# A change to a kernel

A Trainium2 kernel in raw Bass. Each change is traced through the code before it is run; then its result is given, and at the end why.

## The inputs

From the reference program:

~~~python
kernel_name = 'mk_cond_seq_d2_seqx_r4_5f8fd4'
~~~

The reference program's inputs, by name, type and shape:

~~~text
x: float32 [128, 64, 256]
cond_1024: float32 [128, 256]
mask_BxS_bk1: bool [128, 64]
L0_cond_qkv_w: float32 [768, 256]
L0_cond_qkv_b: float32 [768]
L0_cond_proj_w: float32 [256, 256]
L0_cond_proj_b: float32 [256]
L0_cond_fc1_w: float32 [1024, 256]
L0_cond_fc1_b: float32 [1024]
L0_cond_fc2_w: float32 [256, 1024]
L0_cond_fc2_b: float32 [256]
L0_cond_ada_w: float32 [1536, 256]
L0_cond_ada_b: float32 [1536]
L1_cond_W_ada: float32 [256, 256]
L1_cond_b_ada: float32 [256]
L1_cond_ln1_g: float32 [256]
L1_cond_ln1_b: float32 [256]
L1_cond_Wqkv: float32 [3072, 256]
L1_cond_qn_g: float32 [64]
L1_cond_qn_b: float32 [64]
L1_cond_kn_g: float32 [64]
L1_cond_kn_b: float32 [64]
L1_cond_Wout: float32 [256, 1024]
L1_cond_mlp_g: float32 [256]
L1_cond_mlp_b: float32 [256]
L1_cond_Wgate: float32 [8, 256]
L1_cond_fc1s: float32 [8, 1024, 256]
L1_cond_b1s: float32 [8, 1024]
L1_cond_fc2s: float32 [8, 256, 1024]
L1_cond_b2s: float32 [8, 256]
~~~

## The kernel

This version passes the check below. Parts that the changes do not touch are left out, as marked.

~~~python
import numpy as np
import concourse.bass as bass
from concourse import mybir
from contextlib import ExitStack
F32 = mybir.dt.float32
BF16 = mybir.dt.bfloat16
I32 = mybir.dt.int32
U32 = mybir.dt.uint32
U8 = mybir.dt.uint8
F32R = mybir.dt.float32r
ALU = mybir.AluOpType
ACT = mybir.ActivationFunctionType
AX = mybir.AxisListType.X
P = 128
B, S, D = 128, 64, 256
TOK = B * S
NT = TOK // P
DC = D // P
H = 16
HD0 = D // H
HD1 = 64
QK1 = 2 * H * HD1
V1 = H * HD1
MLP = 4 * D
MC = MLP // P
GT = 4
GTOK = GT * P
NG = NT // GT
WQK = QK1 // NG
E = 8
CAP = TOK // E
SH = CAP // P
EPS0, EPS1 = 1e-6, 1e-5
SCALE0, SCALE1 = HD0 ** -0.5, HD1 ** -0.5
HIDE = -1e30
HIGH = -4096
NOSLOT = 4096.0
C_ID, C_UP, C_SAME, C_IOTA = 0, P, 2 * P, 3 * P
C_HEAD = 4 * P
C_PICK = C_HEAD + 8
C_P = C_PICK + 8
C_ROW = C_P + 1
C_GROW = C_ROW + 8
BITS = 30
HALF_BITS = BITS // 2
LOW_UNIT = 2.0 ** -HALF_BITS
RADIX = 5
STAGE = 7
C_TRY = C_GROW + 8
C_STEP = C_TRY + 2 * STAGE * RADIX
C_SIGN = C_STEP + 2 * STAGE * RADIX
C_FULL = C_SIGN + RADIX
C_QUAD = C_FULL + RADIX - 1
C_ALL = C_QUAD + 4
# ... lines 55 to 77 left out
def pipeline(eng, step, n, before, after):
    def edge(i):
        step(i, lambda k: 0 <= i + k < n)
    for i in range(-before, after):
        edge(i)
    with eng.Fori(after, n - before) as i:
        step(i, lambda k: True)
    for i in range(n - before, n + after):
        edge(i)
def pipeline_by(by, eng, step, n, before, after):
    def edge(i):
        step(i, lambda k: 0 <= i + k < n, i % by)
    first = after + -after % by
    last = n - before - (n - before - first) % by
    for i in range(-before, first):
        edge(i)
    with eng.Fori(0, (last - first) // by) as turn:
        for phase in range(by):
            step(by * turn + first + phase, lambda k: True, phase)
    for i in range(last, n + after):
        edge(i)
def later(t):
    return not isinstance(t, int) or t > 0
def split_product(tensor, to, w_hi, w_lo, x_hi, x_lo, start, stop):
    tensor.matmul(to, w_lo, x_hi, start=start, stop=False)
    tensor.matmul(to, w_hi, x_lo, start=False, stop=False)
    return tensor.matmul(to, w_hi, x_hi, start=False, stop=stop)
def split_sum(tensor, to, w_hi, w_lo, x_hi, x_lo, start, stop):
    tensor.matmul(to, w_lo, x_hi, start=start, stop=False, skip_group_check=True)
    tensor.matmul(to, w_hi, x_lo, start=False, stop=False, skip_group_check=True)
    return tensor.matmul(to, w_hi, x_hi, start=False, stop=stop, skip_group_check=True)
class Mem:
    def __init__(self, nc, ctx):
        self.nc, self.ctx, self.sems = nc, ctx, []
    def sb(self, name, shape, dt=F32):
        return self.ctx.enter_context(self.nc.sbuf_tensor(name, shape, dt))
    def ps(self, name, cols):
        return self.ctx.enter_context(self.nc.psum_tensor(name, [P, cols], F32))
    def sem(self, name):
        self.sems.append(self.nc.alloc_semaphore(name))
        return self.sems[-1]
    def clear(self):
        self.nc.all_engine_barrier()
        self.nc.clear_and_free_semaphores(self.sems)
        self.nc.all_engine_barrier()
# ... lines 123 to 177 left out
            def _(pool):
                nc.gpsimd.memset(g.vm[:, :, :, :, :], 0.0).then_inc(cleared, 1)
                nc.gpsimd.memset(g.mhalf[:, :], -0.5).then_inc(cleared, 1)
            @block.scalar
            def _(act):
                act.wait_ge(loaded_c, 16)
                nc.scalar.activation(sT[:, :, :], cT[:, :, :], ACT.Silu).then_inc(silu_done, 1)
# ... lines 185 to 230 left out
def attention0_phase(nc, a, g):
    with ExitStack() as ctx:
# ... lines 233 to 246 left out
        PT = m.sb("a0_PT", [P, 2, H // 2, P])
# ... lines 248 to 257 left out
        VB = 4
# ... lines 259 to 266 left out
        with nc.Block() as block:
            @block.sync
            def _(sp):
                AHEAD = 8
                def load_x(t):
                    if later(t):
                        sp.wait_ge(s["x_in"], 16 * t)
                    sp.dma_start(g.X[:, t, :], a["x"][t]).then_inc(s["x_in"], 16)
                def load_gates(t):
                    if later(t):
                        sp.wait_ge(s["p2"], t)
                    for b in range(2):
                        sp.dma_start(gt[b * S:(b + 1) * S, :],
                                     g.gate_dram[bass.ds(2 * t + b, 1), 0:D].to_broadcast([S, D]))\
                            .then_inc(s["gate"], 16)
# ... lines 282 to 292 left out
            def _(act):
                def step(i, has, turn):
                    if has(-5):
                        act.wait_ge(s["proj"], i - 4)
                        if later(i - 5):
                            act.wait_ge(s["p1"], i - 5)
                        nc.scalar.copy(tmp[:, :], b_pj[:, 0:D]).then_inc(s["proj_out"], 1)
                    if has(-2):
                        act.wait_ge(s["shifted"], i - 1)
# ... lines 302 to 351 left out
                    if isinstance(i, int) and i == NT + 2:
                        act.wait_ge(s["w_in"], 32)
                        nc.scalar.copy(g.w1_hi, w1[:, :, :]).then_inc(s["w_hi"], 1)
                    if isinstance(i, int) and i == NT + 3:
                        nc.scalar.copy(g.w2_hi, w2[:, :, :]).then_inc(s["w_hi"], 1)
                pipeline_by(VB, act, step, NT, 1, 6)
                act.wait_ge(s["w_hi"], 2)
# ... lines 359 to 389 left out
            def _(dve):
                def step(i, has, turn):
# ... lines 392 to 423 left out
                    if has(-1):
# ... lines 425 to 427 left out
                        nc.vector.scalar_tensor_tensor(
                            pa, b_s[:, :].rearrange("p (h k) -> p h k", h=H), g.mrow[:, bass.ds(i - 1, 1)],
                            g.hidden[:, i - 1, :].unsqueeze(1).to_broadcast([P, H, S]),
                            ALU.mult, ALU.add).then_inc(s["scored"], 1)
                        dve.wait_ge(s["scored"], i)
                        nc.vector.reduce_max(mx[:, :], pa, AX).then_inc(s["maxed"], 1)
                        dve.wait_ge(s["maxed"], i)
                        nc.vector.tensor_tensor(pa, pa, mx[:, :].unsqueeze(2).to_broadcast([P, H, S]),
                                                ALU.subtract).then_inc(s["shifted"], 1)
                    if isinstance(i, int) and i == NT + 3:
# ... lines 438 to 542 left out
def mlp0_phase(nc, a, g):
    with ExitStack() as ctx:
# ... lines 545 to 554 left out
        RING = 4
        LAG = 2
# ... lines 557 to 571 left out
        with nc.Block() as block:
            @block.sync
            def _(sp):
                sp.dma_start(b1[:, :], a["fc1_0_b"]).then_inc(s["b1"], 16)
                sp.dma_start(b2[:, :], a["fc2_0_row"].to_broadcast([P, D])).then_inc(s["b2"], 16)
                def load_gates(i):
                    if later(i):
                        sp.wait_ge(s["p2"], 2 * i)
                    for b in range(2):
                        rows = g.gate_dram[bass.ds(2 * GT * i, 2 * GT), D:2 * D]\
                            .rearrange("(t b) d -> b t d", b=2)
                        sp.dma_start(gt[b * S:(b + 1) * S, :, :], rows[b:b + 1].to_broadcast([S, GT, D]))\
                            .then_inc(s["gate"], 16)
                def load_w(i):
                    if later(i):
                        sp.wait_ge(s["wsplit"], 2 * i)
                    sp.dma_start(wst[:, :, :], a["qkv1_w"][:, :, bass.ds(WQK * i, WQK)]).then_inc(s["wst"], 16)
                load_gates(0)
                load_w(0)
                for w, n in ((g.wgate, "gate_w"), (g.qn, "qn"), (g.kn, "kn")):
                    sp.dma_start(w, a[n]).then_inc(g.loaded1, 16)
                with sp.Fori(1, NG) as i:
# ... lines 594 to 596 left out
            def _(act):
                def modulate(i, n):
                    for c, b in ((c, b) for c in range(DC) for b in range(2 * GT)):
                        if (c * 2 * GT + b) // 4 != n - 2:
                            continue
                        if c == 0 and b == 0:
                            act.wait_ge(s["xT"], i + 1)
                            if later(i):
                                act.wait_ge(s["h_lo"], i)
                                act.wait_ge(s["h_hi"], i)
                        col = bass.ds(2 * GT * i + b, 1)
                        last = nc.scalar.activation(hT[:, c, b * S:(b + 1) * S], b_x[c][:, b * S:(b + 1) * S],
                                                    ACT.Identity, scale=g.sc_m[:, c, col], bias=g.sh_m[:, c, col])
                        if c == DC - 1 and b == 2 * GT - 1:
                            last.then_inc(s["hT"], 1)
                def step(i, has, turn):
                    for n in range(MC):
                        if has(0):
# ... lines 615 to 625 left out
                            elif later(i):
                                act.wait_ge(s["y"], at - RING + 1)
                            nc.scalar.copy(u_hi[:, n % RING, :], uf[:, n % RING, :]).then_inc(s["u_hi"], 1)
                        if has(1) and 2 <= n < 6:
                            modulate(i + 1, n)
# ... lines 631 to 633 left out
            def _(pool):
                def step(i, has):
                    if has(2):
                        pool.wait_ge(s["eps"], i + 3)
                        nc.gpsimd.tensor_tensor(rstd[:, :], veps[:, :], g.mhalf[:, 0:GT], ALU.pow)\
                            .then_inc(s["rstd"], 1)
                pipeline(pool, step, NG, 2, 1)
            @block.vector
            def _(dve):
                def moments(i):
                    for k in range(GT):
                        nc.vector.bn_stats(st[:, k, :], g.X[:, GT * i + k, :]).then_inc(s["stats"], 1)
                    dve.wait_ge(s["stats"], GT * (i + 1))
                    if later(i):
                        dve.wait_ge(s["xhat"], GT * i)
                    dve.sem_inc(s["held"], 1)
                    for k in range(GT):
                        nc.vector.bn_aggr(mv[:, k, :], st[:, k, :]).then_inc(s["aggr"], 1)
                    dve.wait_ge(s["aggr"], GT * (i + 1))
                    nc.vector.tensor_scalar(veps[:, :], mv[:, :, 1], EPS0, None, ALU.add).then_inc(s["eps"], 1)
                def normal(i):
                    dve.wait_ge(s["rstd"], i + 1)
                    if later(i):
                        dve.wait_ge(s["xT"], i)
                    for k in range(GT):
                        nc.vector.tensor_scalar(xhat[:, k, :], g.X[:, GT * i + k, :], mv[:, k, 0:1], rstd[:, k:k + 1],
                                                ALU.subtract, ALU.mult).then_inc(s["xhat"], 1)
                def split_w(i):
# ... lines 662 to 667 left out
                    dve.wait_ge(s["wmean"], i + 1)
                    nc.vector.tensor_tensor(heads, heads, wmean[:, :, :].unsqueeze(3)
                                            .to_broadcast([P, DC, WQK // HD1, HD1]), ALU.subtract)\
                        .then_inc(s["wcen"], 1)
                    dve.wait_ge(s["wcen"], i + 1)
                    at = bass.ds(WQK * i, WQK)
                    nc.vector.tensor_copy(g.wq_hi[:, :, at], wst[:, :, :]).then_inc(s["wsplit"], 1)
                    dve.wait_ge(s["wsplit"], 2 * i + 1)
                    nc.vector.tensor_tensor(g.wq_lo[:, :, at], wst[:, :, :], g.wq_hi[:, :, at].bitcast(F32),
                                            ALU.subtract).then_inc(s["wsplit"], 1)
                def split_h(i, p):
                    dve.wait_ge(s["hT"], i + 1)
                    if later(i) and later(i - 1):
                        dve.wait_ge(s["u"], MC * (i - 1))
                    nc.vector.tensor_copy(h_hi[:, p, :, :], hT[:, :, :]).then_inc(s["h_hi"], 1)
                    dve.wait_ge(s["h_hi"], i + 1)
                    nc.vector.tensor_tensor(h_lo[:, p, :, :], hT[:, :, :], h_hi[:, p, :, :].bitcast(F32),
                                            ALU.subtract).then_inc(s["h_lo"], 1)
                def add(i, p, q):
                    if q == 0:
                        if not later(i):
                            dve.wait_ge(s["b2"], 16)
                        dve.wait_ge(s["gate"], 32 * (i + 1))
                        dve.wait_ge(s["y"], MC * (i + 1))
                    n = 2 * i + q
                    tiles = bass.ds(GT * i + 2 * q, 2)
                    nc.vector.tensor_tensor(tmp[:, :, :], b_y[p][q][:, :].rearrange("p (k d) -> p k d", k=2),
                                            b2[:, :].unsqueeze(1).to_broadcast([P, 2, D]), ALU.add)\
                        .then_inc(s["p1"], 1)
                    dve.wait_ge(s["p1"], n + 1)
# ... lines 698 to 702 left out
                def low(i, n):
                    at = MC * i + n
                    dve.wait_ge(s["u_hi"], at + 1)
                    nc.vector.tensor_tensor(u_lo[:, n % RING, :], uf[:, n % RING, :],
                                            u_hi[:, n % RING, :].bitcast(F32), ALU.subtract).then_inc(s["u_lo"], 1)
# ... lines 708 to 726 left out
                def transpose_x(i):
                    pe.wait_ge(s["xhat"], GT * (i + 1))
                    if later(i):
                        pe.wait_ge(s["hT"], i)
                    for c in range(DC):
                        for k in range(GT):
                            last = nc.tensor.transpose(b_x[c][:, k * P:(k + 1) * P],
                                                       xhat[:, k, c * P:(c + 1) * P], ident)
                    last.then_inc(s["xT"], 1)
                def up(i, n, p):
                    if n == 0:
                        pe.wait_ge(s["h_lo"], i + 1)
                    if n >= 2:
                        pe.wait_ge(s["gelu"], MC * i + n - 1)
                    elif later(i):
                        pe.wait_ge(s["gelu"], MC * i + n - 1)
                    for kc in range(DC):
                        cols = slice(n * P, (n + 1) * P)
                        last = split_product(nc.tensor, b_u[n % 2][:, :], g.w1_hi[:, kc, cols], g.w1_lo[:, kc, cols],
                                             h_hi[:, p, kc, :], h_lo[:, p, kc, :], kc == 0, kc == DC - 1)
                    last.then_inc(s["u"], 1)
                def down(i, n, p):
                    at = MC * i + n
                    if n == 0 and later(i) and later(i - 1):
                        pe.wait_ge(s["p1"], 2 * (i - 1))
                    pe.wait_ge(s["u_hi"], at + 1)
                    pe.wait_ge(s["u_lo"], at + 1)
                    for k in range(GT):
                        toks = slice(k * P, (k + 1) * P)
                        to = b_y[p][k // 2][:, (k % 2) * D:(k % 2 + 1) * D]
                        last = split_sum(nc.tensor, to, u_hi[:, n % RING, toks], u_lo[:, n % RING, toks],
                                         g.w2_hi[:, n, :], g.w2_lo[:, n, :], n == 0 and k % 2 == 0, n == MC - 1)
                    last.then_inc(s["y"], 1)
                def step(i, has, turn):
                    for n in range(MC):
                        if has(0):
                            up(i, n, turn % 2)
                        if has(1) and n == 1:
                            transpose_x(i + 1)
                        if n >= LAG:
                            if has(0):
                                down(i, n - LAG, turn % 2)
                        elif has(-1):
                            down(i - 1, n - LAG + MC, (turn - 1) % 2)
                pipeline_by(2, pe, step, NG, 2, 1)
        m.clear()
def attention1_phase(nc, a, out, g):
    with ExitStack() as ctx:
# ... lines 775 to 793 left out
        PT = m.sb("a1_PT", [P, H // 2, P])
        o_hi, o_lo = (m.sb("a1_o_" + n, [P, V1], F32R) for n in ("hi", "lo"))
        xs = m.sb("a1_xs", [P, D])
        xsT = m.sb("a1_xsT", [P, DC, P])
        wout = m.sb("a1_wout", [P, H // 2, D])
        b_qk = m.ps("a1_bqk", QK1)
        b_a = m.ps("a1_ba", H * S)
        BK = 512
        b_b = [m.ps(f"a1_bb{n}", BK) for n in range(2)]
        names = ("stats aggr eps rstd xhat xT hT h_hi h_lo qk sq red vq rq qkn qkT q_out k_out v v_out s maxed "
                 "shifted exped summed recip probs pT0 pT1 pT_out o o_hi o_lo proj res xsT xsT_out lg lg_out "
                 "stored wout wv_in wv_hi wv_lo wout_hi wout_lo pe_held").split()
        s = {n: m.sem("a1_" + n) for n in names}
# ... lines 807 to 810 left out
        QG = 4
        with nc.Block() as block:
            @block.sync
            def _(sp):
                def store(t):
                    sp.wait_ge(s["res"], t + 1)
                    sp.dma_start(g.tok_dram[t][:, 0:D], xs[:, :]).then_inc(s["stored"], 16)
                    sp.dma_start(out[t], xs[:, :]).then_inc(s["stored"], 16)
                sp.dma_start(wv, a["qkv1_w"][:, :, QK1:]).then_inc(s["wv_in"], 16)
                sp.dma_start(wout[:, :, :], a["out1_w"]).then_inc(s["wout"], 16)
                with sp.Fori(0, NT) as t:
                    store(t)
                sp.wait_ge(s["stored"], 32 * NT)
            @block.scalar
            def _(act):
                def step(i, has, turn):
                    def exps():
                        act.wait_ge(s["shifted"], i)
                        nc.scalar.activation(pr[:, :, :], pr[:, :, :], ACT.Exp, scale=SCALE1).then_inc(s["exped"], 1)
                    def values_out(n):
                        act.wait_ge(s["v"], 2 * i + n + 1)
                        for b in range(2):
                            nc.scalar.copy(vs[n * S:(n + 1) * S, turn % 2, b, :],
                                           b_a[b * S:(b + 1) * S, n * BK:(n + 1) * BK]).then_inc(s["v_out"], 1)
                    if has(0):
                        for n in range(QG):
                            act.wait_ge(s["qk"], QG * i + n + 1)
                            if later(i):
                                act.wait_ge(s["red"], QG * i + n - QG + 1)
                            nc.scalar.activation(sq[:, n * BK:(n + 1) * BK], b_qk[:, n * BK:(n + 1) * BK],
                                                 ACT.Square).then_inc(s["sq"], 1)
                            if n == 0 and has(-1):
                                exps()
                    elif has(-1):
                        exps()
                    if has(0):
                        values_out(0)
                    if has(-2):
                        act.wait_ge(s["lg"], i - 1)
                        nc.scalar.copy(g.lg[:, :, bass.ds(i - 2, 1)], b_b[1][:, 0:E].unsqueeze(2))\
                            .then_inc(s["lg_out"], 1)
                    if has(-1):
                        for n in range(2):
                            act.wait_ge(s[f"pT{n}"], i)
                            nc.scalar.copy(PT[:, 4 * n:4 * n + 4, :].rearrange("p j q -> p (j q)"), b_b[n][:, :])\
                                .then_inc(s["pT_out"], 1)
                    if has(0):
                        values_out(1)
                    if has(-1):
                        act.wait_ge(s["o"], i)
                        for n in range(2):
                            nc.scalar.copy(o_hi[:, n * BK:(n + 1) * BK], b_b[n][:, :]).then_inc(s["o_hi"], 1)
                    if has(0):
                        act.wait_ge(s["qkT"], i + 1)
                        nc.scalar.activation(qT[:, :, :].rearrange("p j t -> p (j t)"), b_qk[:, 0:V1], ACT.Identity,
                                             bias=g.qn[:, 1:2], scale=g.qn[:, 0:1]).then_inc(s["q_out"], 1)
                        nc.scalar.activation(kT[:, :, :].rearrange("p j t -> p (j t)"), b_qk[:, V1:QK1], ACT.Identity,
                                             bias=g.kn[:, 1:2], scale=g.kn[:, 0:1]).then_inc(s["k_out"], 1)
                    if has(0) and not later(i):
                        act.wait_ge(s["wout"], 16)
                        nc.scalar.copy(wout_hi, wout[:, :, :]).then_inc(s["wout_hi"], 1)
                act.wait_ge(s["wv_in"], 16)
                nc.scalar.copy(g.wv_hi, wv).then_inc(s["wv_hi"], 1)
                act.wait_ge(g.loaded1, 16 * 3)
                pipeline_by(2, act, step, NT, 0, 3)
            @block.gpsimd
            def _(pool):
                def step(i, has):
                    if has(1):
                        pool.wait_ge(s["eps"], i + 2)
                        nc.gpsimd.tensor_tensor(rstd[:, :], veps[:, :], g.mhalf[:, 0:1], ALU.pow)\
                            .then_inc(s["rstd"], 1)
                    if has(0):
                        for n in range(QG):
                            pool.wait_ge(s["vq"], QG * i + n + 1)
                            nc.gpsimd.tensor_tensor(rq[:, 8 * n:8 * n + 8], vq[:, 8 * n:8 * n + 8],
                                                    g.mhalf[:, 0:8], ALU.pow).then_inc(s["rq"], 1)
                pipeline(pool, step, NT, 1, 3)
            @block.vector
            def _(dve):
                def step(i, has):
                    def sums(n):
                        dve.wait_ge(s["sq"], QG * i + n + 1)
                        nc.vector.reduce_sum(ss[:, n * 8:(n + 1) * 8],
                                             sq[:, n * BK:(n + 1) * BK].rearrange("p (h d) -> p h d", d=HD1), AX)\
                            .then_inc(s["red"], 1)
                    def scaled(n):
                        if n == 0 and later(i):
                            dve.wait_ge(s["qkT"], i)
                        dve.wait_ge(s["rq"], QG * i + n + 1)
                        nc.vector.tensor_tensor(
                            qk[:, n * BK:(n + 1) * BK].rearrange("p (h d) -> p h d", d=HD1),
                            b_qk[:, n * BK:(n + 1) * BK].rearrange("p (h d) -> p h d", d=HD1),
                            rq[:, 8 * n:8 * n + 8].unsqueeze(2).to_broadcast([P, 8, HD1]), ALU.mult)\
                            .then_inc(s["qkn"], 1)
                    def moments(n):
                        dve.wait_ge(s["red"], QG * i + n + 1)
                        nc.vector.tensor_scalar(vq[:, 8 * n:8 * n + 8], ss[:, 8 * n:8 * n + 8], 1.0 / HD1, EPS1,
                                                ALU.mult, ALU.add).then_inc(s["vq"], 1)
                    if has(0):
                        dve.wait_ge(s["xT"], i + 1)
                        for c in range(DC):
                            last = nc.vector.scalar_tensor_tensor(
                                hT[:, c, :].rearrange("p (b t) -> p b t", b=2),
                                b_b[1][:, c * P:(c + 1) * P].rearrange("p (b t) -> p b t", b=2),
                                g.ln1g[:, c:c + 1],
                                g.sh_1[:, c, bass.ds(2 * i, 2)].unsqueeze(2).to_broadcast([P, 2, S]),
                                ALU.mult, ALU.add)
                        last.then_inc(s["hT"], 1)
# ... lines 920 to 924 left out
                    if has(-2):
                        dve.wait_ge(s["proj"], i - 1)
                        if later(i - 2):
                            dve.wait_ge(s["stored"], 32 * (i - 2))
                            dve.wait_ge(s["xsT"], i - 2)
                        nc.vector.tensor_tensor(xs[:, :], g.X[:, i - 2, :], b_b[0][:, 0:D], ALU.add)\
                            .then_inc(s["res"], 1)
                    if has(0) and not later(i):
                        dve.wait_ge(s["wv_hi"], 1)
                        nc.vector.tensor_tensor(g.wv_lo, wv, g.wv_hi.bitcast(F32), ALU.subtract).then_inc(s["wv_lo"], 1)
# ... lines 935 to 937 left out
                    if has(-1):
                        dve.wait_ge(s["s"], i)
                        nc.vector.reduce_max(mx[:, :], b_a[:, :].rearrange("p (h k) -> p h k", h=H), AX)\
                            .then_inc(s["maxed"], 1)
                    if has(1):
                        nc.vector.bn_aggr(mv[:, :], st[:, :]).then_inc(s["aggr"], 1)
                    if has(-1):
                        dve.wait_ge(s["maxed"], i)
                        nc.vector.tensor_tensor(pr[:, :, :], b_a[:, :].rearrange("p (h k) -> p h k", h=H),
                                                mx[:, :].unsqueeze(2).to_broadcast([P, H, S]), ALU.subtract)\
                            .then_inc(s["shifted"], 1)
                    if has(1):
# ... lines 950 to 954 left out
                    if has(-2):
                        dve.wait_ge(s["xsT"], i - 1)
                        nc.vector.tensor_copy(xsT[:, :, :].rearrange("p c t -> p (c t)"), b_b[0][:, 0:D])\
                            .then_inc(s["xsT_out"], 1)
                    if has(-1):
                        dve.wait_ge(s["exped"], i)
# ... lines 961 to 964 left out
                    if has(-1):
# ... lines 966 to 968 left out
                        nc.vector.tensor_tensor(pr[:, :, :], pr[:, :, :],
                                                rs[:, :].unsqueeze(2).to_broadcast([P, H, S]), ALU.mult)\
                            .then_inc(s["probs"], 1)
                    if has(0):
# ... lines 973 to 979 left out
                        dve.wait_ge(s["rstd"], i + 2)
                        if later(i + 1):
                            dve.wait_ge(s["xT"], i + 1)
                        nc.vector.tensor_scalar(xhat[:, :], g.X[:, i + 1, :], mv[:, 0:1], rstd[:, 0:1],
                                                ALU.subtract, ALU.mult).then_inc(s["xhat"], 1)
                    if has(0):
                        for n in range(2, QG):
                            scaled(n)
                    if has(-1):
                        for n in range(2):
                            cols = slice(n * BK, (n + 1) * BK)
                            dve.wait_ge(s["o_hi"], 2 * (i - 1) + n + 1)
                            nc.vector.tensor_tensor(o_lo[:, cols], b_b[n][:, :], o_hi[:, cols].bitcast(F32),
                                                    ALU.subtract).then_inc(s["o_lo"], 1)
                    if has(0) and not later(i):
                        dve.wait_ge(s["wout_hi"], 1)
                        nc.vector.tensor_tensor(wout_lo, wout[:, :, :], wout_hi.bitcast(F32), ALU.subtract)\
                            .then_inc(s["wout_lo"], 1)
                dve.wait_ge(g.loaded1, 16 * 3)
                pipeline(dve, step, NT, 1, 3)
            @block.tensor
            def _(pe):
                def step(i, has, turn):
                    if has(-1):
                        pe.wait_ge(s["q_out"], i)
                        pe.wait_ge(s["k_out"], i)
                        pe.wait_ge(s["v_out"], 4 * i)
                        pe.sem_inc(s["pe_held"], 1)
                        for j in range(H // 2):
                            for r in range(2):
                                feats = slice(r * HD1, (r + 1) * HD1)
                                for b in range(2):
                                    toks = slice(b * S, (b + 1) * S)
                                    last = nc.tensor.matmul(b_a[toks, r * BK + j * S:r * BK + (j + 1) * S],
                                                            qT[feats, j, toks], kT[feats, j, toks],
                                                            start=True, stop=True)
                        last.then_inc(s["s"], 1)
                    if has(-2):
                        pe.wait_ge(s["res"], i - 1)
                        for c in range(DC):
                            last = nc.tensor.transpose(b_b[0][:, c * P:(c + 1) * P], xs[:, c * P:(c + 1) * P], ident)
                        last.then_inc(s["xsT"], 1)
                    def turn_qk(first, end):
                        for n in range(first, end):
                            pe.wait_ge(s["qkn"], QG * i + n + 1)
                            for j in range(QG * n, QG * n + QG):
                                last = nc.tensor.transpose(b_qk[:, j * P:(j + 1) * P], qk[:, j * P:(j + 1) * P], ident)
                        if end == QG:
                            last.then_inc(s["qkT"], 1)
                    def turn_next():
                        pe.wait_ge(s["xhat"], i + 2)
                        for c in range(DC):
                            last = nc.tensor.transpose(b_b[1][:, c * P:(c + 1) * P],
                                                       xhat[:, c * P:(c + 1) * P], ident)
                        last.then_inc(s["xT"], 1)
                    def values(n):
                        cols = slice(n * BK, (n + 1) * BK)
                        for kc in range(DC):
                            last = split_product(nc.tensor, b_a[:, cols], h_hi[:, kc, :], h_lo[:, kc, :],
                                                 g.wv_hi[:, kc, cols], g.wv_lo[:, kc, cols], kc == 0, kc == DC - 1)
                        last.then_inc(s["v"], 1)
                    if has(0):
                        pe.wait_ge(s["h_hi"], i + 1)
                        pe.wait_ge(s["h_lo"], i + 1)
                        for n in range(QG):
                            cols = slice(n * BK, (n + 1) * BK)
                            for kc in range(DC):
                                last = split_product(nc.tensor, b_qk[:, cols], h_hi[:, kc, :], h_lo[:, kc, :],
                                                     g.wq_hi[:, kc, cols], g.wq_lo[:, kc, cols],
                                                     kc == 0, kc == DC - 1)
                            last.then_inc(s["qk"], 1)
                        if not later(i):
                            pe.wait_ge(s["wv_lo"], 1)
                        if has(-1):
                            pe.wait_ge(s["shifted"], i)
                        values(0)
                        values(1)
                    if has(-2):
                        pe.wait_ge(s["xsT_out"], i - 1)
                        for kc in range(DC):
                            last = nc.tensor.matmul(b_b[1][:, 0:E], xsT[:, kc, :], g.wgate[:, kc, :],
                                                    start=(kc == 0), stop=(kc == DC - 1))
                        last.then_inc(s["lg"], 1)
                    if has(-1):
                        pe.wait_ge(s["probs"], i)
                        for n in range(2):
                            if n == 1 and has(-2):
                                pe.wait_ge(s["lg_out"], i - 1)
                            for k in range(4):
                                j = 4 * n + k
                                last = nc.tensor.transpose(b_b[n][:, k * P:(k + 1) * P],
                                                           pr[:, 2 * j:2 * j + 2, :].rearrange("p h k -> p (h k)"),
                                                           ident)
                            last.then_inc(s[f"pT{n}"], 1)
                    if has(0):
                        turn_qk(0, 2)
                    if has(-1):
                        pe.wait_ge(s["pT_out"], 2 * i)
                        pe.sem_inc(s["pe_held"], 1)
                        for mm in range(4):
                            for b in range(2):
                                toks = slice(b * S, (b + 1) * S)
                                for c in range(2):
                                    for r in range(2):
                                        keys = slice(r * S, (r + 1) * S)
                                        j = 2 * mm + c
                                        last = nc.tensor.matmul(
                                            b_b[r][c * HD1:(c + 1) * HD1, mm * P + b * S:mm * P + (b + 1) * S],
                                            vs[keys, (turn - 1) % 2, b, j * HD1:(j + 1) * HD1], PT[keys, j, toks],
                                            start=True, stop=True)
                        last.then_inc(s["o"], 1)
                    if has(0):
                        turn_qk(2, QG)
                    if has(-1):
                        if not later(i - 1):
                            pe.wait_ge(s["wout_lo"], 1)
                        for kc in range(H // 2):
                            if kc % (H // 4) == 0:
                                pe.wait_ge(s["o_lo"], 2 * (i - 1) + kc // (H // 4) + 1)
                                if kc and has(1):
                                    turn_next()
                            rows = slice(kc * P, (kc + 1) * P)
                            last = split_product(nc.tensor, b_b[0][:, 0:D], o_hi[:, rows], o_lo[:, rows],
                                                 wout_hi[:, kc, :], wout_lo[:, kc, :], kc == 0, kc == H // 2 - 1)
                        last.then_inc(s["proj"], 1)
                    elif has(1):
                        turn_next()
                pe.wait_ge(g.loaded1, 16 * 3)
                pipeline_by(2, pe, step, NT, 1, 3)
        m.clear()
def route_phase(nc, a, g):
    with ExitStack() as ctx:
        m = Mem(nc, ctx)
        TB = TOK // 16
        mx = m.sb("r_mx", [P, NT])
        sm = m.sb("r_sm", [P, NT])
        rs = m.sb("r_rs", [P, NT])
        pb = m.sb("r_prob", [P, E, NT])
        pbt = m.sb("r_prob_t", [P, NT, E])
        part = m.sb("r_part", [P, 2, TB], I32)
        hif, lof = m.sb("r_hif", [P, TB]), m.sb("r_lof", [P, TB])
# ... lines 1121 to 1137 left out
        R = 32
        PARTS = 4
# ... lines 1140 to 1154 left out
        def over_tiles(x, n=NT):
            return x.unsqueeze(1).to_broadcast([P, E, n])
        def row_of(i):
            return cst[:, C_TRY + RADIX * i:C_TRY + RADIX * (i + 1)]
        def step_of(i):
            return cst[:, C_STEP + RADIX * i:C_STEP + RADIX * (i + 1)]
        def tried(i):
            return row_of(i) if i % STAGE == 0 else cand[:, :]
        whole = nc.allow_low_precision(reason="counts are whole numbers up to 512")
        with whole, nc.Block() as block:
            @block.sync
            def _(sp):
                for to, n in ((g.e_w1, "fc1s"), (g.e_w2, "fc2s")):
                    sp.dma_start(to, a[n][0]).then_inc(g.loaded_e, 16)
                sp.dma_start(g.e_b1, a["b1s"]).then_inc(g.loaded_e, 16)
                sp.dma_start(g.e_lnw, a["mlp_ln"]).then_inc(g.loaded_e, 16)
                sp.dma_start(g.e_b2, a["b2s"].to_broadcast([P, E, D])).then_inc(g.loaded_e, 16)
                sp.wait_ge(s["prob_t"], 1)
                sp.dma_start(g.tok_dram.rearrange("t p d -> p t d")[:, :, D:D + E], pbt[:, :, :]).then_inc(s["saved"], 16)
                sp.wait_ge(s["saved"], 16)
            @block.scalar
            def _(act):
                def table_part(kind, q):
                    of = slice(q * (NT // 2 // PARTS), (q + 1) * (NT // 2 // PARTS))
                    to = (iota, iota_r, tile_no)[kind][:, of, :, :]
                    if kind < 2:
                        src = cst[:, C_IOTA:C_IOTA + R].unsqueeze(1).unsqueeze(3)
                    else:
                        src = cst[:, C_IOTA:C_IOTA + NT].rearrange("p (t u) -> p t u", u=2)[:, of, :].unsqueeze(2)
                    nc.scalar.activation(to, src.to_broadcast([P, NT // 2 // PARTS, R, 2]), ACT.Copy,
                                         scale=float(R) if kind == 1 else 1.0).then_inc(s["tables"], 1)
                nc.scalar.copy(same[:, :], cst[:, C_SAME:C_SAME + P]).then_inc(s["same"], 1)
                act.wait_ge(s["sub"], 1)
                nc.scalar.activation(pb[:, :, :], pb[:, :, :], ACT.Exp).then_inc(s["exp"], 1)
                act.wait_ge(s["prob"], 1)
                nc.scalar.copy(pbt[:, :, :], pb[:, :, :].rearrange("p e t -> p t e")).then_inc(s["prob_t"], 1)
                for i in range(2 * STAGE):
                    if i % STAGE == 0:
# ... lines 1193 to 1217 left out
            def _(pool):
# ... lines 1219 to 1224 left out
                for h in range(2):
                    for k in range(GT):
                        c = h * GT + k
                        nc.gpsimd.indirect_dma_start(
                            g.xg[h][:, k, :], None, g.tok_dram.rearrange("t p d -> (t p) d"),
                            bass.IndirectOffsetOnAxis(g.rows[:, 0, c:c + 1], 0)).then_inc(g.gathered[h], 16)
            @block.vector
            def _(dve):
                nc.vector.reduce_max(mx[:, :], g.lg[:, :, :].rearrange("p e t -> p t e"), AX).then_inc(s["max"], 1)
                dve.wait_ge(s["max"], 1)
                nc.vector.tensor_tensor(pb[:, :, :], g.lg[:, :, :], over_tiles(mx[:, :]), ALU.subtract)\
                    .then_inc(s["sub"], 1)
                dve.wait_ge(s["exp"], 1)
# ... lines 1238 to 1326 left out
                def spread(x, e):
                    return x[:, e, :].rearrange("p (t u) -> p t u", u=2).unsqueeze(2).to_broadcast([P, NT // 2, R, 2])
                for e in range(E + 2):
                    if e < E:
# ... lines 1331 to 1376 left out
                def step(e, has, par):
                    if has(0):
                        pe.wait_ge(s["hot_hi"], e + 1)
                        pe.wait_ge(s["pair"], e + 1)
                        pe.wait_ge(s["pair_p"], e + 1)
                        if later(e) and later(e - 1):
                            pe.wait_ge(s["rows_out"], 4 * (e - 1))
                        for t in range(NT):
                            last = nc.tensor.matmul(b_l[par][0:R, 0:2 * R], hot_hi[:, par, t // 2, :, t % 2],
                                                    pair[:, par, t // 2, :, t % 2], start=(t == 0), stop=(t == NT - 1))
                        last.then_inc(s["lists"], 1)
                pipeline_by(2, pe, step, E, 0, 2)
        m.clear()
def experts_phase(nc, a, out, g):
    with ExitStack() as ctx:
        m = Mem(nc, ctx)
        w1, w2, b2, lnw = g.e_w1, g.e_w2, g.e_b2, g.e_lnw
        HALF = 2
        NI = HALF * E
        RING = 4
        LAG = 2
# ... lines 1398 to 1419 left out
        def half_of(w, part, n):
            return w[:, n * (w.shape[1] // 2):(n + 1) * (w.shape[1] // 2), :]
        with nc.Block() as block:
            @block.sync
            def _(sp):
                for e in range(1, E):
                    sp.wait_ge(s["w1_hi"], 2 * e)
                    sp.wait_ge(s["w1_lo"], 2 * e)
                    sp.dma_start(w1[:, :, :], a["fc1s"][e]).then_inc(s["w1_in"], 16)
                    sp.wait_ge(s["w2_hi"], 2 * e)
                    sp.wait_ge(s["w2_lo"], 2 * e)
                    sp.dma_start(w2[:, :, :], a["fc2s"][e]).then_inc(s["w2_in"], 16)
            @block.scalar
            def _(act):
                def high_w1(e, n):
                    if n == 0 and e >= 1:
                        act.wait_ge(s["w1_in"], 16 * e)
                    if n == 0 and e >= 2:
                        act.wait_ge(s["u"], MC * HALF * (e - 1))
                    nc.scalar.copy(half_of(w1_hi[e % 2], "hi", n), half_of(w1, "in", n)).then_inc(s["w1_hi"], 1)
                def high_w2(e, n):
                    if n == 0 and e >= 1:
                        act.wait_ge(s["w2_in"], 16 * e)
                    if n == 0 and e >= 2:
                        act.wait_ge(s["y"], MC * HALF * (e - 1))
                    nc.scalar.copy(half_of(w2_hi[e % 2], "hi", n), half_of(w2, "in", n)).then_inc(s["w2_hi"], 1)
                for i in range(-2, NI):
                    e, h = i // HALF, i % HALF
                    for n in range(MC):
                        if i >= 0:
# ... lines 1450 to 1456 left out
                            if at >= RING:
                                act.wait_ge(s["y"], at - RING + 1)
                            nc.scalar.copy(u_hi[:, n % RING, :], uf[:, n % RING, :]).then_inc(s["u_hi"], 1)
                        if e + 1 < E and h == 0 and n in (3, 4):
                            high_w1(e + 1, n - 3)
# ... lines 1462 to 1472 left out
            def _(pool):
                rows_of = g.tok_dram.rearrange("t p d -> (t p) d")
                out_rows = out.rearrange("t p d -> (t p) d")
                for i in range(-1, NI + 1):
                    j = i + 3
                    if 2 <= j < NI:
# ... lines 1479 to 1482 left out
                        for k in range(GT):
                            c = (j % HALF) * GT + k
                            nc.gpsimd.indirect_dma_start(
                                xg[j % 4][:, k, :], None, rows_of,
                                bass.IndirectOffsetOnAxis(g.rows[:, j // HALF, c:c + 1], 0))\
                                .then_inc(s[f"gather{j % 4}"], 16)
                    if i == -1:
# ... lines 1490 to 1518 left out
                def low_w1(e, n):
                    dve.wait_ge(s["w1_hi"], 2 * e + n + 1)
                    nc.vector.tensor_tensor(half_of(w1_lo[e % 2], "lo", n), half_of(w1, "in", n),
                                            half_of(w1_hi[e % 2], "hi", n).bitcast(F32), ALU.subtract)\
                        .then_inc(s["w1_lo"], 1)
                def low_w2(e, n):
                    dve.wait_ge(s["w2_hi"], 2 * e + n + 1)
                    nc.vector.tensor_tensor(half_of(w2_lo[e % 2], "lo", n), half_of(w2, "in", n),
                                            half_of(w2_hi[e % 2], "hi", n).bitcast(F32), ALU.subtract)\
                        .then_inc(s["w2_lo"], 1)
# ... lines 1529 to 1547 left out
                def normal(i):
                    dve.wait_ge(s["rstd"], i + 1)
                    if i >= 1:
                        dve.wait_ge(s["xT"], i)
                    for k in range(GT):
                        nc.vector.tensor_scalar(xhat[:, k, :], xg[i % 4][:, k, 0:D], mv[:, k, 0:1], rstd[:, k:k + 1],
                                                ALU.subtract, ALU.mult).then_inc(s["xhat"], 1)
                def split_h(i):
                    dve.wait_ge(s["hT"], DC * (i + 1))
                    if i >= 2:
                        dve.wait_ge(s["u"], MC * (i - 1))
                    nc.vector.tensor_copy(h_hi[:, i % 2, :, :], hT[:, :, :]).then_inc(s["h_hi"], 1)
                    dve.wait_ge(s["h_hi"], i + 1)
                    nc.vector.tensor_tensor(h_lo[:, i % 2, :, :], hT[:, :, :], h_hi[:, i % 2, :, :].bitcast(F32),
                                            ALU.subtract).then_inc(s["h_lo"], 1)
# ... lines 1563 to 1603 left out
                def transpose_x(i):
                    pe.wait_ge(s["xhat"], GT * (i + 1))
                    if later(i):
                        pe.wait_ge(s["hT"], DC * i)
                    for c in range(DC):
                        for k in range(GT):
                            last = nc.tensor.transpose(b_x[c][:, k * P:(k + 1) * P],
                                                       xhat[:, k, c * P:(c + 1) * P], ident)
                    last.then_inc(s["xT"], 1)
                def up(i, h, n, p):
                    if n == 0:
                        pe.wait_ge(s["h_lo"], i + 1)
                    if n >= 2 or later(i):
                        pe.wait_ge(s["gelu"], MC * i + n - 1)
                    for kc in range(DC):
                        cols = slice(n * P, (n + 1) * P)
                        last = split_product(nc.tensor, b_u[n % 2][:, :], w1_hi[p][:, kc, cols], w1_lo[p][:, kc, cols],
                                             h_hi[:, h, kc, :], h_lo[:, h, kc, :], kc == 0, kc == DC - 1)
                    last.then_inc(s["u"], 1)
                def down(i, h, n, p):
                    at = MC * i + n
                    if n == 0 and later(i) and later(i - 1):
                        pe.wait_ge(s["y1"], 2 * (i - 1))
                    pe.wait_ge(s["u_hi"], at + 1)
                    pe.wait_ge(s["u_lo"], at + 1)
                    for k in range(GT):
                        toks = slice(k * P, (k + 1) * P)
                        to = b_y[h][k // 2][:, (k % 2) * D:(k % 2 + 1) * D]
                        last = split_sum(nc.tensor, to, u_hi[:, n % RING, toks], u_lo[:, n % RING, toks],
                                         w2_hi[p][:, n, :], w2_lo[p][:, n, :], n == 0 and k % 2 == 0, n == MC - 1)
                    last.then_inc(s["y"], 1)
# ... lines 1635 to 1662 left out
def program(nc, a, out, phases=9):
    with ExitStack() as ctx:
# ... lines 1665 to 1670 left out
        g.lg = m.sb("expert_scores", [P, E, NT])
# ... lines 1672 to 1674 left out
        g.tok_dram = nc.dram_tensor("tokens", [NT, P, D + E], F32, kind="Internal").ap()
        g.gate_dram = nc.dram_tensor("gates_of_rows", [B, 2 * D], F32, kind="Internal").ap()
# ... lines 1677 to 1699 left out
            g.wgate = m0.sb("wgate", [P, DC, E])[:, :, :]
# ... lines 1701 to 1715 left out
def feature_major(v):
    return np.ascontiguousarray(v.reshape(-1, P).T)
def weight(w):
    return np.ascontiguousarray(w.T.reshape(-1, P, w.shape[0]).transpose(1, 0, 2))
def heads_in_order(v):
    return np.ascontiguousarray(v.reshape(2, 2, 4 * HD0, -1).swapaxes(0, 1)).reshape(v.shape)
def odd_heads_last(v):
    return np.ascontiguousarray(v.reshape(H // 2, 2, v.shape[0] // H, -1).swapaxes(0, 1)).reshape(v.shape)
def halves_paired(v):
    return np.ascontiguousarray(v.reshape(2, H // 2, v.shape[0] // H, -1).swapaxes(0, 1)).reshape(v.shape)
def layouts(x, cond_1024, mask_BxS_bk1, **w):
# ... lines 1727 to 1730 left out
    return {
# ... lines 1732 to 1757 left out
        "qn": np.stack([np.tile(n[L1 + "qn_g"], 2), np.tile(n[L1 + "qn_b"], 2)], 1),
        "kn": np.stack([np.tile(n[L1 + "kn_g"], 2), np.tile(n[L1 + "kn_b"], 2)], 1),
# ... lines 1760 to 1766 left out
def kernel(**inputs):
    import concourse.bacc as bacc
    from concourse.bass_utils import run_bass_kernel_spmd
    nc = bacc.Bacc("TRN2", target_bir_lowering=False, num_devices=1)
    arrays = {"in_" + n: v for n, v in layouts(**inputs).items()}
    a = {n[3:]: nc.dram_tensor(n, v.shape, mybir.dt.from_np(v.dtype), kind="ExternalInput").ap()
         for n, v in arrays.items()}
    out = nc.dram_tensor("out", [NT, P, D], F32, kind="ExternalOutput").ap()
    program(nc, a, out)
    r = run_bass_kernel_spmd(nc, [arrays], core_ids=[0])
    return r.results[0]["out"].reshape(B, S, D)
~~~

## The check

Each version is built for the chip and then run in the instruction-level simulator with its race detector on. The run must end, and the outputs must be finite and agree with the reference within bounds. A version can fail by a data race, a semaphore race, a deadlock, NaN or inf, wrong values, a read of memory that it has not written, or a refusal by the build. The simulator fills memory that was never written with NaN and refuses most reads of bytes that still belong to an earlier tile. The race detector takes semaphore waits and drains, with what follows from them, as order. Queue order serves between TensorE's matmuls and transposes, except in the row-tile case below; on another engine it does not order a compute instruction's write after an earlier compute instruction's read, whatever the distance. It also counts as data races, when nothing orders them, two engines on one PSUM bank and 32-partition quadrant, reads included; two matmuls from different row tiles of one tiling mode into one bank and quadrant; and two Pool instructions in which different Q7 cores both read or both write the same 16 partitions, the cores being counted from each operand's start partition. A wait on an engine's compute instruction covers its earlier compute instructions. Most reads of SBUF or PSUM bytes last written under another tensor's name are refused, padding included.

## Change 1, to the kernel above

~~~diff
--- before.py
+++ after.py
@@ -845,10 +845,6 @@
                         exps()
                     if has(0):
                         values_out(0)
-                    if has(-2):
-                        act.wait_ge(s["lg"], i - 1)
-                        nc.scalar.copy(g.lg[:, :, bass.ds(i - 2, 1)], b_b[1][:, 0:E].unsqueeze(2))\
-                            .then_inc(s["lg_out"], 1)
                     if has(-1):
                         for n in range(2):
                             act.wait_ge(s[f"pT{n}"], i)
@@ -860,6 +856,10 @@
                         act.wait_ge(s["o"], i)
                         for n in range(2):
                             nc.scalar.copy(o_hi[:, n * BK:(n + 1) * BK], b_b[n][:, :]).then_inc(s["o_hi"], 1)
+                    if has(-2):
+                        act.wait_ge(s["lg"], i - 1)
+                        nc.scalar.copy(g.lg[:, :, bass.ds(i - 2, 1)], b_a[:, 0:E].unsqueeze(2))\
+                            .then_inc(s["lg_out"], 1)
                     if has(0):
                         act.wait_ge(s["qkT"], i + 1)
                         nc.scalar.activation(qT[:, :, :].rearrange("p j t -> p (j t)"), b_qk[:, 0:V1], ACT.Identity,
@@ -1004,6 +1004,8 @@
                         pe.wait_ge(s["q_out"], i)
                         pe.wait_ge(s["k_out"], i)
                         pe.wait_ge(s["v_out"], 4 * i)
+                        if has(-3):
+                            pe.wait_ge(s["lg_out"], i - 2)
                         pe.sem_inc(s["pe_held"], 1)
                         for j in range(H // 2):
                             for r in range(2):
@@ -1054,17 +1056,9 @@
                             pe.wait_ge(s["shifted"], i)
                         values(0)
                         values(1)
-                    if has(-2):
-                        pe.wait_ge(s["xsT_out"], i - 1)
-                        for kc in range(DC):
-                            last = nc.tensor.matmul(b_b[1][:, 0:E], xsT[:, kc, :], g.wgate[:, kc, :],
-                                                    start=(kc == 0), stop=(kc == DC - 1))
-                        last.then_inc(s["lg"], 1)
                     if has(-1):
                         pe.wait_ge(s["probs"], i)
                         for n in range(2):
-                            if n == 1 and has(-2):
-                                pe.wait_ge(s["lg_out"], i - 1)
                             for k in range(4):
                                 j = 4 * n + k
                                 last = nc.tensor.transpose(b_b[n][:, k * P:(k + 1) * P],
@@ -1090,6 +1084,14 @@
                         last.then_inc(s["o"], 1)
                     if has(0):
                         turn_qk(2, QG)
+                    if has(-2):
+                        pe.wait_ge(s["xsT_out"], i - 1)
+                        if has(0):
+                            pe.wait_ge(s["v_out"], 4 * (i + 1))
+                        for kc in range(DC):
+                            last = nc.tensor.matmul(b_a[:, 0:E], xsT[:, kc, :], g.wgate[:, kc, :],
+                                                    start=(kc == 0), stop=(kc == DC - 1))
+                        last.then_inc(s["lg"], 1)
                     if has(-1):
                         if not later(i - 1):
                             pe.wait_ge(s["wout_lo"], 1)
~~~

### Trace

1. The hunks, in order.
 - ACT: the router-score copy (waits `lg`, increments `lg_out`) leaves its place before the `pT` copies.
 - ACT: it returns after the `o_hi` copies and reads `b_a[:, 0:E]` instead of `b_b[1][:, 0:E]`.
 - PE: `if has(-3): pe.wait_ge(s["lg_out"], i - 2)` is added before the scores matmuls, inside `has(-1)`.
 - PE: the logits matmuls into `b_b[1]` are removed with `xsT_out >= i - 1`, and so is `lg_out >= i - 1` before the second `pT` group.
 - PE: the logits return after `turn_qk(2, QG)`, into `b_a[:, 0:E]` (first bank of `b_a`), with the waits `xsT_out` and, under `has(0)`, `v_out >= 4 * (i + 1)`.

2. Trips. NT = 64. PE runs edges -1..3, the loop over 4..61, and edges 62..66. Logits of tile i-2 exist for i = 2..65. Scores of tile i-1 exist for i = 1..64.

3. Operands. The output is 8 fp32 columns in one bank, and ACT may read PSUM. `b_a` is a written PSUM tensor, and the matmul starts with `start=(kc == 0)`, so the copy reads fresh columns. This is legal.

4. Do the removed waits expose `b_b[0]`? DVE reads it for `xsT_out` in step i, and PE then writes `pT0` into it. PE waits `probs >= i`; in DVE's step the `xsT` copy precedes `probs`, so that wait covers it. At i = 65 `has(-1)` is false and nothing overwrites `b_b[0]`. For `b_b[1]`, the `hT` reader is covered by `h_hi >= i + 1` when `has(0)` holds, and the earlier `o_lo` reader by PE's own `o_lo` waits in the projection. At i = 64 there was no `turn_next` in step 63. Both banks are covered.

5. Can the logits meet the values still in `b_a`? In step 10 they wait `v_out >= 44`; ACT makes four increments per step, so both `values_out` calls of step 10 are done. The DVE readers of the scores are behind `shifted >= 10`, taken before `values(0)`. At i = 64 there are no values, and `probs >= 64` covers the scores' DVE readers. Nothing is left open there.

6. Does the order deadlock? ACT reaches `values_out(1)` and the `o_hi` copies without needing `lg`. PE increments `lg` after `turn_qk(2, QG)`, which needs `qkn` from DVE, placed before the `o_lo` waits. ACT then takes `lg`, followed by `qkT`, already issued. The next step's `q_out` comes after. No cycle appears.

7. Does the logits' reader finish before the next writer of the bank? In step i = 3, scores wait `lg_out >= 1`, the copy of step 2. In step 10 the value is 8, the copy of step 9. In step 64 it is 62, the copy of step 63. These counts match one increment per step from i = 2.

8. What protects step 65? `has(-1)` asks 0 <= 64 < 64, which is false, so the whole block with the new `lg_out` wait is skipped. `has(-2)` asks 63 < 64, which is true, so logits of tile 63 are written to `b_a[:, 0:E]`. The previous logits, tile 62, were written in step 64 (`lg` = 63) and are read by ACT's copy raising `lg_out` to 63.

9. Does another wait imply `lg_out >= 63`? PE in step 65 takes `res >= 64` and `xsT_out >= 64`. `res` 64 rests on `proj >= 64`, `stored >= 32 * 63` and `xsT >= 63`. `proj` 64 rests on `o_lo` 128, and that on `o_hi` 128. ACT issues both `o_hi` copies before the `lg` copy, so waiting on them covers nothing later. `stored` comes from SP, which waits on `res`. `xsT_out` 64 rests on PE's `xsT` 64. `v_out` is skipped because `has(0)` is false. No printed path includes the ACT copy. In the DVE step some lines are left out; none is guessed at, and the printed waits give no such order.

10. Buffer `xsT` itself: DVE rewrites it in step 65 after `xsT >= 64`, a transpose queued behind step 64's logits, and the Trainium skill states that matmuls complete in program order. That reuse is ordered.

11. Weighing. In the steady loop the move is guarded. In the drain, PE's write at i = 65 and ACT's read from step 64 touch the same bytes, bank and quadrants with nothing between them. The Trainium skill calls a TensorE write and a ScalarE read of one bank and quadrant at once a collision. The projection's duration may separate them in time, but that is no order. The race detector is expected to report it before any wrong value appears.

Verdict before the run: it fails with a data race (chance of passing: 6 in 100).

### Result

The version failed with a data race.

~~~text
PsumBankConflict: PSUM bank conflict (core 0): PE WRITE(a1_ba) and the earlier Activation READ(a1_ba) both use PSUM bank 4, partitions 0-31, and nothing orders them: the earlier instruction is Activation instruction #2500 and engine PE is only synchronized with Activation instructions through #2499.
Prior Instruction I-5776 : ACT TensorCopy wait:S[a1_lg]>=63 out=[dt.float32@expert_scores_set+62:[[512, 128], [64, 8]]] in=[dt.float32@a1_ba_set:[[1024, 128], [1, 8]]]  update:S[a1_lg_out]++1
Current Instruction I-7665 :  PE Matmult wait:S[a1_xsT_out]>=64 out=[dt.float32@a1_ba_set:[[1024, 128], [1, 8]]] in=[dt.float32@wgate_set:[[16, 128], [1, 8]], dt.float32@a1_xsT_set:[[256, 128], [1, 128]]] start_tensor_calc=True stop_tensor_calc=False tile_size=(128, 128) tile_position=(0, 0) 
~~~

## Trying a fix

Steps 8 and 9 found this: the PE write waiting `a1_xsT_out` >= 64 is step 65's logits, and the unordered reader, ACT #2500 waiting `a1_lg` >= 63, is step 64's copy. Repair: the logits themselves must wait `lg_out >= i - 2`, here 63.

~~~diff
--- before.py
+++ after.py
@@ -1087,4 +1087,6 @@
                     if has(-2):
                         pe.wait_ge(s["xsT_out"], i - 1)
+                        if has(-3):
+                            pe.wait_ge(s["lg_out"], i - 2)
                         if has(0):
                             pe.wait_ge(s["v_out"], 4 * (i + 1))
~~~

Before the logits of step i, `lg_out` can reach i - 2 from the copies of steps 2 to i - 1, so step 65 waits for exactly the reader named. Earlier steps already take the same count at the scores. Step 64's copy needs only `lg` 63, already issued by PE, so no cycle arises. Step 2 skips the wait. The remaining risk is a fault hidden in the last copy or in left-out lines, which seems small. Chance of passing: 95 in 100.

The patched version passed the check.

The run passes, which bears out the wait on the logits, though the patched version was not run on a chip. It cures the fault and keeps the move. In steps 3 to 64 it repeats the scores' count, so it adds order only at step 65, giving up that write's overlap with step 64's copy. "must wait" is too strong: the wait moved out of the scores' `has(-1)` to the top of `step` would also serve.

## Why change 1 failed

The Trainium skill's PSUM page gives the rule: a TensorE write and a ScalarE read in one bank and quadrant need ordering, and the hardware does not arbitrate. Before the change, the wait at the second `pT` group covered each copy in its own step, up to the last step with a successor writing logits. The hazard is real on a chip; whether the two would overlap there was not run.

The trace in hindsight. Steps 8 and 9 decided it, and both hold: step 8 found a logits write outside the new guard, and step 9 showed that no printed chain covers the copy.

The patched version, which adds only the wait, settles for the check the doubts closed in steps 4 to 7 and 10: the removed waits, the values still in `b_a`, a cycle, the steady count and the reuse of `xsT`. Step 9 noted the left-out DVE lines and did not rest on them.

To carry over. When a PSUM result moves to another bank in a software pipeline, evaluate the condition around the new reader wait and the one around each write at the edge trips. A guard under `has(-1)` is skipped in the step of the last write under `has(-2)`, so that write is protected only if a wait outside `has(-1)` in its own step covers its last reader, as in the patched version, or a wait taken in an earlier step already does, as the old wait at the second `pT` group did.
